# A change to a kernel

A Trainium2 kernel in raw Bass. Each change is traced through the code before it is run; then its result is given, and at the end why.

## The inputs

From the reference program:

~~~python
kernel_name = 'mk_adaln_d1_jaxref_r8_268de6'
~~~

The reference program's inputs, by name, type and shape:

~~~text
L0_attn_x: float32 [4, 512, 128]
L0_attn_norm_w: float32 [128]
L0_attn_in_w: float32 [512, 128]
L0_attn_in_b: float32 [512]
L0_attn_dwa_k: float32 [256, 1, 4]
L0_attn_dwa_b: float32 [256]
L0_attn_A: float32 [256, 16]
L0_attn_Bm: float32 [16, 256]
L0_attn_sym_k: float32 [256, 1, 9]
L0_attn_sym_b: float32 [256]
L0_attn_pw_w: float32 [256, 256]
L0_attn_pw_b: float32 [256]
L0_attn_ha_w: float32 [128, 256]
L0_attn_ha_b: float32 [128]
L0_attn_hb_w: float32 [128, 256]
L0_attn_hb_b: float32 [128]
L0_attn_fuse_w: float32 [256, 256]
L0_attn_fuse_b: float32 [256]
L0_attn_out_w: float32 [128, 256]
L0_attn_out_b: float32 [128]
L0_ffn_router_w: float32 [160, 128]
L0_ffn_expert_bias: float32 [160]
L0_ffn_w_gate: float32 [160, 64, 128]
L0_ffn_w_down: float32 [160, 128, 64]
L0_ffn_w_gate_shared: float32 [64, 128]
L0_ffn_w_down_shared: float32 [128, 64]
L0_c: float32 [4, 128]
L0_wmod: float32 [128, 768]
~~~

## The kernel

This version passes the check below. Parts that the changes do not touch are left out, as marked.

~~~python
from contextlib import ExitStack
import concourse.bass as bass
from concourse import mybir
F32 = mybir.dt.float32
F16 = mybir.dt.float16
ALU = mybir.AluOpType
ACT = mybir.ActivationFunctionType
AX = mybir.AxisListType
P = 128
B, L, D = 4, 512, 128
DI = 2 * D
ML = DI // P
DS, DC = 16, 4
KS = 9
PADL = KS // 2
NT = L // P
E, TOPK, INTER = 160, 8, 64
ROUTED_SCALE = 2.5
PAIRS = E // 2
WS = 16.0
ES = 64.0
CS = 16.0
YS = CS * ES
DUOS = PAIRS // 2
ALL = B * DUOS
HOLD = 2
LAG = 4
SRING = 4
GRING = 3
CRING = 4
AHEAD = 3
WCOLS = 1024
# ... lines 33 to 38 stand in the diff
V = {}
_at = 0
for _n, _w in (("norm_w", 1), ("in_b", 4), ("dwa_b", ML), ("sym_b", ML), ("pw_b", ML),
               ("ha_b", 1), ("hb_b", 1), ("dwa_k", ML * DC), ("sym_k", ML * KS), ("A", ML * DS), ("BmT", ML * DS),
               ("cT", B)):
    V[_n] = (_at, _w)
    _at += _w
NV = _at
M = {}
# ... lines 48 to 51 left out
    _at += _w
NM = _at
C = {}
_at = 0
for _n, _w in (("id", P), ("ones2", P), ("isym", L)):
# ... lines 57 to 82 stand in the diff
    att(0, "square")
    setup(3)
    att(0, "rms")
    setup(4)
    att(0, "hi")
    att(0, "low")
# ... lines 89 to 117 stand in the diff
    att(0, "ya1")
    setup(8)
    att(1, "square")
    att(1, "rms")
    att(0, "yb0")
    att(0, "yb1")
    att(0, "gy0")
    att(0, "gy1")
    att(1, "hi")
    att(1, "low")
    att(0, "o0")
    att(0, "o1")
    att(1, "turn")
    att(0, "x2")
# ... lines 132 to 158 stand in the diff
    att(0, "sum")
    att(1, "silu0")
    att(0, "cT")
# ... lines 162 to 181 stand in the diff
        duo(ALL + d)
    end(B - 1)
def build(nc, x, vecs, mats, wmod_d, outT_d, consts, rows, frow_d, symT, rsgT, sdT, idf_c, w_d, out):
    rowd = nc.dram_tensor("rows_mod", (1, (B - 1) * MODC), F32, kind="Internal").ap()
    cd = nc.dram_tensor("combine", (B, E, L), F32, kind="Internal").ap()
    with ExitStack() as ctx:
# ... lines 188 to 191 left out
        bank = [ctx.enter_context(nc.psum_tensor(f"bank{i}", [P, 512], F32)) for i in range(8)]
        TB, A1, A2, A3, A4, U0, U1, Y = bank
        TBh = TB[:].bitcast(F16)
        U = (U0, U1)
        w32 = sb("w32", [P, (PIECES + SHIFT) * WCOLS])
# ... lines 197 to 199 left out
        idf = sb("idf", [P, P])
# ... lines 201 to 205 left out
        wc_h, wc_l = sb("wc_h", [P, KS * DI], F16), sb("wc_l", [P, KS * DI], F16)
# ... lines 207 to 214 left out
        wo = sb("wo", [P, ML, D])
# ... lines 216 to 220 left out
        inb2, nws = sb("inb2", [P, ML]), sb("nws", [P, 1])
# ... lines 222 to 224 left out
        res = sb("res", [P, B * NT, D])
        t1, h = sb("t1", [P, NT, D]), sb("h", [P, NT, D])
        h0 = sb("h0", [P, NT, D])
        hr_h, hr_l = sb("hr_h", [P, NT, D], F16), sb("hr_l", [P, NT, D], F16)
        hnT = sb("hnT", [P, 2, L + 2 * PADL], F16)
        attw = sb("attw", [P, KS * DI])
        s32 = attw[:, 0:1024].rearrange("p (m l) -> p m l", m=ML)
        gate = attw[:, 1024:2048].rearrange("p (m l) -> p m l", m=ML)
# ... lines 233 to 236 left out
        pr, key, cw = (sb(n, [P, NT, E]) for n in ("pr", "key", "cw"))
# ... lines 238 to 242 left out
        ve, rstd, nb, mhalf, eps5 = (sb(n, [P, B * NT]) for n in ("ve", "rstd", "nb", "mhalf", "eps5"))
        ms, mse, rms, ve2, rstd2, nb2, eps6 = (sb(n, [P, NT]) for n in ("ms", "mse", "rms", "ve2", "rstd2", "nb2", "eps6"))
# ... lines 245 to 266 left out
        def v(name, i=0, n=1):
            at = V[name][0] + i
            return vec[:, at:at + n]
        def m(name, i=0, n=None):
            at, w = M[name]
            return mat[:, at + i:at + (w if n is None else i + n)]
        def k(name, rows=P):
            at, w = C[name]
# ... lines 275 to 286 left out
        ld_w = [sem(f"ld_w{i}") for i in range(PIECES)]
# ... lines 288 to 293 left out
        def modr(c, j, n=NT):
            return mod[:, c:c + 1, j * D:(j + 1) * D].broadcast_to([P, n, D])
        def staged(i):
            return w32[:, (i + SHIFT) * WCOLS:(i + SHIFT + 1) * WCOLS]
        def high(i, at=0, n=WCOLS):
            return w16[:, i * 2 * WCOLS + at:i * 2 * WCOLS + at + n]
        def low(i, at=0, n=WCOLS):
            return w16[:, (i * 2 + 1) * WCOLS + at:(i * 2 + 1) * WCOLS + at + n]
        def pair(J, q, kind):
# ... lines 303 to 310 stand in the diff
        @block.sync
        def _(sp):
            sp.dma_start(vec[:], vecs).then_inc(s["ld_vec"], 16)
            xv = x.rearrange("b (n p) d -> b p n d", p=P)
            def load_chunk(c):
                sp.dma_start(res[:, c * NT:(c + 1) * NT], xv[c]).then_inc(s[f"x_in{c}"], 16)
            load_chunk(0)
            sp.dma_start(wmod, wmod_d).then_inc(s["ld_wmod"], 16)
            sp.dma_start(mat[:, 0:NM], mats).then_inc(s["ld_mat"], 16)
            sp.dma_start(symr, symT.broadcast_to([P, KS * DI])).then_inc(s["ld_sym"], 16)
            sp.dma_start(idf[:], idf_c).then_inc(s["ld_idf"], 16)
            sp.dma_start(cst[:], consts).then_inc(s["ld_cst"], 16)
            sp.dma_start(outT[:], outT_d.rearrange("p (m d) -> p m d", m=ML)).then_inc(s["ld_outT"], 16)
            sp.dma_start(brow[:], rows.broadcast_to([P, E + D])).then_inc(s["ld_rows"], 16)
            sp.dma_start(frow, frow_d).then_inc(s["ld_frow"], 16)
            for c in range(1, B):
# ... lines 327 to 341 stand in the diff
                    sp.wait_ge(s["c_out"], 32 * (c + 1))
                if J >= CRING:
                    sp.wait_ge(s["gm"], J - CRING + 1)
                else:
                    sp.wait_ge(s["fold3"], 1)
                    sp.wait_ge(s["fold2"], 1)
                    sp.wait_ge(s["wb_ps"], 1)
                of = cd[c, 4 * d:4 * d + 4, :].rearrange("(h q) t -> h (q t)", h=2).rearrange("(o h) k -> o h k", o=1)
                sp.dma_start(cr[J % CRING], of.broadcast_to([INTER, 2, 2 * L]))\
                    .then_inc(ld_c[J % CRING], 16)
            def att(c, n):
                if n == "zmv":
                    if c:
                        sp.wait_ge(s["y_ps"], 2 * c)
                    else:
                        sp.wait_ge(s["zs_zero"], 1)
                        sp.wait_ge(s["zs_one"], 1)
                    sp.wait_ge(s["zh_set"], c + 1)
                    sp.wait_ge(s["zl_set"], c + 1)
                    for q in range(DC):
                        w = slice(32 * q, 32 * q + DS)
                        sp.dma_start(zs[w], zp[w, :, q:q + L]).then_inc(s["z_mv"], 16)
                elif n == "c_out":
                    sp.wait_ge(s["cT_set"], 2 * c + 1)
                    sp.dma_start(cd[c, 0:P, :], cT0[:]).then_inc(s["c_out"], 16)
                    sp.wait_ge(s["cT_set"], 2 * c + 2)
                    sp.dma_start(cd[c, P:E, :], cT1[:]).then_inc(s["c_out"], 16)
            def duo(J):
                if J == 0:
                    for i in range(AHEAD):
                        load(i)
                if J + AHEAD < ALL:
                    load(J + AHEAD)
# ... lines 375 to 381 stand in the diff
            g = nc.gpsimd
            g.memset(hnT[:, :, 0:PADL], 0.0).then_inc(s["pads"], 1)
            g.memset(hnT[:, :, PADL + L:], 0.0).then_inc(s["pads"], 1)
            g.memset(mhalf[:], -0.5).then_inc(s["eps_set"], 1)
            g.memset(eps5[:], 1e-5).then_inc(s["eps_set"], 1)
            g.memset(eps6[:], 1e-6).then_inc(s["eps_set"], 1)
            pool.wait_ge(s["eps_set"], 3)
            def setup(n):
                if n == 1:
                    pool.wait_ge(s["pool_zero"], 1)
                    g.memset(onec[:, DS:DS + 1], 1.0).then_inc(s["one_set"], 1)
                    pool.wait_ge(s["ld_vec"], 16)
                    for mm in range(ML):
                        for q in range(DC):
                            g.tensor_copy(bm4[:, mm, 32 * q:32 * q + DS], v("BmT", mm * DS, DS))
                        for q in (0, 32):
                            g.tensor_scalar(scol[:, mm, q:q + KS], v("sym_k", mm * KS, KS), v("in_b", ML + mm), None,
                                            ALU.mult)
                            g.tensor_copy(scol[:, mm, q + KS:q + KS + 1], v("sym_b", mm))
                        last = g.tensor_copy(a1[:, mm, 32:32 + DS], v("A", mm * DS, DS))
                    last.then_inc(s["bm_set"], 1)
                elif n == 2:
                    g.memset(zp[:, :, 0:1], 0.0).then_inc(s["pads"], 1)
                    g.memset(zp[:, :, L + 1:], 0.0).then_inc(s["pads"], 1)
                    g.memset(zs[:], 0.0).then_inc(s["zs_zero"], 1)
                    pool.wait_ge(s["zs_zero"], 1)
                    g.memset(zs[0:32, 0], WS).then_inc(s["zs_one"], 1)
            def att(c, n):
                if n == "stat":
                    w = slice(c * NT, (B if c else 1) * NT)
                    pool.wait_ge(s["aggr"], c + 1)
                    g.tensor_tensor(ve[:, w], mv[:, w, 1], eps5[:, w], ALU.add).then_inc(s["ve_set"], 1)
                    pool.wait_ge(s["ve_set"], c + 1)
                    g.tensor_tensor(rstd[:, w], ve[:, w], mhalf[:, w], ALU.pow).then_inc(s["rstd_set"], 1)
                elif n == "rms":
                    pool.wait_ge(s["sq_set"], c + 1)
                    g.tensor_tensor(mse[:], ms[:], eps6[:], ALU.add).then_inc(s["mse_set"], 1)
                    pool.wait_ge(s["mse_set"], c + 1)
                    g.tensor_tensor(rms[:], mse[:], mhalf[:, 0:NT], ALU.pow).then_inc(s["rms_set"], 1)
                elif n == "rstd2":
                    pool.wait_ge(s["aggr2"], c + 1)
                    g.tensor_tensor(ve2[:], mv2[:, :, 1], eps5[:, 0:NT], ALU.add).then_inc(s["ve2_set"], 1)
                    pool.wait_ge(s["ve2_set"], c + 1)
                    g.tensor_tensor(rstd2[:], ve2[:], mhalf[:, 0:NT], ALU.pow).then_inc(s["rstd2_set"], 1)
            walk(setup, att, nothing, nothing, nothing)
        @block.scalar
        def _(act):
# ... lines 429 to 438 left out
            def setup(n):
                if n == 0:
                    act.wait_ge(s["ld_vec"], 16)
                    a(scb, v("cT", 0, B).rearrange("p (b o) -> p b o", o=1).broadcast_to([P, B, P]), ACT.Silu)\
                        .then_inc(s["scb_set"], 1)
                    act.wait_ge(s["pool_zero"], 1)
                    for mm in range(ML):
                        for q in range(DC):
                            last = a(ak[:, mm, 32 * q:32 * q + DS], v("A", mm * DS, DS), ACT.Identity,
                                     scale=v("dwa_k", mm * DC + q))
                    last.then_inc(s["ak_set"], 1)
                    rows_of(0)
                elif n == 2:
                    act.wait_ge(s["row_ps"], 1)
                    a(row4[:, 0:512], A1[0:B], ACT.Copy)
                    a(row4[:, 512:MODC], A2[0:B, 0:MODC - 512], ACT.Copy).then_inc(s["row_half"], 1)
                elif n == 4:
                    taps_hi(0)
                    taps_hi(1)
                elif n == 5:
                    taps_hi(2)
                    act.wait_ge(s["sc_ps"], 1)
                    a(rsym[0:32], A3[0:32, 0:DI], ACT.Copy, scale=ES)
                    a(tmp_h[32:64, 0], A3[32:64, 0:DI], ACT.Copy, scale=ES).then_inc(s["sc_hi"], 1)
                    act.wait_ge(s["winf_set"], 2)
                    a(win_h[:], winf[:, 0:DI], ACT.Copy).then_inc(s["win_hi"], 1)
                    act.wait_ge(s["nws_set"], 2)
                    act.wait_ge(s["fold2"], 1)
                    a(wz_h[:], A4[:, 0:P], ACT.Identity, scale=nws[:, 0:1]).then_inc(s["wz_hi"], 1)
                elif n == 7:
                    act.wait_ge(s["fold3"], 1)
                    a(waf_h[:], Y[:, 0:DI], ACT.Copy, scale=ES / WS).then_inc(s["waf_hi"], 1)
                    act.wait_ge(s["wb_ps"], 1)
                    a(wb[:].rearrange("p m o -> p (m o)"), TB[:], ACT.Copy, scale=ES).then_inc(s["wb_set"], 1)
                elif n == 8:
                    act.wait_ge(s["ld_rows"], 16)
                    a(rrtr[0:32], ebias[0:32], ACT.Copy, scale=ES)
                    a(tmp_h[32:64, 2, 0:E], ebias[32:64], ACT.Copy, scale=ES).then_inc(s["rr_set"], 1)
                    act.wait_ge(s["ld_rsg"], 16)
                    a(rsg_h[:], rsg[:], ACT.Copy, scale=ES).then_inc(s["rsg_hi"], 1)
                    act.wait_ge(s["ld_sd"], 16)
                    a(sdw[:], sdf[:], ACT.Copy, scale=YS).then_inc(s["sdw_set"], 1)
            def piece(i0, i1):
                for i in range(i0, i1):
                    act.wait_ge(ld_w[i], 16)
                    if i >= SHIFT:
# ... lines 485 to 498 stand in the diff
                    if c:
                        act.wait_ge(s["hnT_ps"], c)
                    for t in range(NT):
                        last = a(hr_h[:, t, :], h[:, t, :], ACT.Square, scale=D ** -0.5, accum_out=ms[:, t:t + 1])
                    last.then_inc(s["sq_set"], 1)
                elif n == "hi":
                    act.wait_ge(s["rms_set"], c + 1)
                    for t in range(NT):
                        a(hr_h[:, t, :], h[:, t, :], ACT.Identity, scale=rms[:, t:t + 1]).then_inc(s["hr_hi"], 1)
                elif n == "zh":
# ... lines 509 to 514 left out
                    a(zp[:, 0, 1:L + 1], A4[:], ACT.Identity, bias=zb[:, 0:1]).then_inc(s["zh_set"], 1)
                elif n == "hnT":
# ... lines 517 to 520 left out
                    a(hnT[:, :, PADL:PADL + L], TBh.rearrange("p (a l) -> p a l", a=2), ACT.Copy)\
                        .then_inc(s["hnT_set"], 1)
                elif n in ("silu0", "silu1"):
                    q = int(n[4])
                    if c:
# ... lines 526 to 545 stand in the diff
                elif n == "xh":
                    b = c % 2
                    act.wait_ge(s["h2T_ps"], c + 1)
                    if c >= 2:
                        act.wait_ge(s["up_ps"], 2 * DUOS * (c - 1))
                    a(x_h[b][:], TB[:], ACT.Copy).then_inc(s["xh_set"], 1)
                elif n == "prob":
                    if c:
                        act.wait_ge(s["cw_set"], c)
                    for q in range(2):
                        act.wait_ge(s["lg_ps"], 2 * c + q + 1)
                        a(pr[:, 2 * q:2 * q + 2, :], (A4, A3)[q][:, 0:2 * E].rearrange("p (n e) -> p n e", n=2),
                          ACT.Sigmoid, scale=1.0 / ES).then_inc(s["pr_set"], 1)
                elif n == "ss":
# ... lines 560 to 562 left out
                    a(ss32[:], TB[0:INTER, :], ACT.Silu, scale=1.0 / ES).then_inc(s["ss_set"], 1)
                elif n == "cT_sb":
                    if c:
                        act.wait_ge(s["c_out"], 32 * c)
                    act.wait_ge(s["cT_ps"], 2 * c + 1)
                    a(cT0[:], A4[:], ACT.Copy).then_inc(s["cT_set"], 1)
                    act.wait_ge(s["cT_ps"], 2 * c + 2)
                    a(cT1[:], A3[0:E - P, :], ACT.Copy).then_inc(s["cT_set"], 1)
            def duo(J):
                def silu(q):
                    act.wait_ge(s["up_ps"], 2 * J + q + 1)
                    a(sr[J % SRING][:, q * L:(q + 1) * L], U[q][:], ACT.Silu, scale=1.0 / ES).then_inc(s["s_done"], 1)
                if J < ALL:
                    if J >= SRING:
                        act.wait_ge(s["lo_set"], J - SRING + 1)
# ... lines 578 to 586 stand in the diff
                    if n >= GRING:
                        act.wait_ge(s["dn_ps"], n - GRING + 1)
                    elif n == 0:
                        act.wait_ge(s["row_ps"], 1)
                        act.wait_ge(s["rr_set"], 2)
# ... lines 592 to 594 left out
            def evict(c):
                act.wait_ge(s["dn_ps"], (c + 1) * DUOS)
                act.wait_ge(s["gb_set"], 4)
                if c:
                    act.wait_ge(s["yT_ps"], c)
                a(yT[:], Y[:], ACT.Identity, scale=gbc[:, c:c + 1]).then_inc(s["y_set"], 1)
            def end(c):
# ... lines 602 to 605 left out
        def _(dve):
            e = nc.vector
            def gains(rw, mag, sgn, done):
                e.tensor_scalar(rw[:, 1, :], rw[:, 1, :], 1.0, None, ALU.add).then_inc(done, 1)
                e.tensor_scalar(rw[:, 4, :], rw[:, 4, :], 1.0, None, ALU.add).then_inc(done, 1)
                e.tensor_scalar(sgn, rw[:, 2, :], 0.0, 2.0, ALU.is_ge, ALU.mult).then_inc(done, 1)
                dve.wait_ge(done, 3)
                e.scalar_tensor_tensor(out=mag, in0=sgn, scalar=-1.0, in1=rw[:, 2, :], op0=ALU.add, op1=ALU.mult)\
                    .then_inc(done, 1)
                dve.wait_ge(done, 4)
                e.tensor_scalar(mag, mag, 0.25, None, ALU.max).then_inc(done, 1)
                dve.wait_ge(done, 5)
                e.scalar_tensor_tensor(out=rw[:, 2, :], in0=sgn, scalar=-1.0, in1=mag, op0=ALU.add, op1=ALU.mult)\
                    .then_inc(done, 1)
            def taps(q):
                return slice(q * KS * DI // SYMQ, (q + 1) * KS * DI // SYMQ)
            def sym(q):
                w = symr[:, taps(q)].rearrange("p (t o) -> p t o", o=DI)
                e.tensor_tensor(w, w, over(winf[:, DI:], KS // SYMQ), ALU.mult).then_inc(s["sym_set"], 1)
# ... lines 625 to 628 left out
            def setup(n):
# ... lines 630 to 685 left out
            def gates():
                dve.wait_ge(s["gb_ps"], 1)
                e.tensor_scalar(gbs[:], TB[:, 0:B], 0.0, 2.0, ALU.is_ge, ALU.mult).then_inc(s["gb_set"], 1)
# ... lines 689 to 692 left out
                e.tensor_scalar(gbm[:], gbm[:], 0.25, 1.0 / YS, ALU.max, ALU.mult).then_inc(s["gb_set"], 1)
# ... lines 694 to 701 left out
            def att(c, n):
                tiles = slice(c * NT, c * NT + NT)
                xc = res[:, tiles, :]
                if n == "stat":
                    all_ = range(c, B if c else 1)
                    w = slice(c * NT, (all_[-1] + 1) * NT)
                    for i in all_:
                        dve.wait_ge(s[f"x_in{i}"], 16)
                        for t in range(i * NT, i * NT + NT):
                            last = e.bn_stats(st[:, t, :], res[:, t, :])
# ... lines 712 to 715 left out
                    last.then_inc(s["aggr"], 1)
                elif n == "nb":
                    w = slice(c * NT, (B if c else 1) * NT)
                    dve.wait_ge(s["rstd_set"], c + 1)
                    e.scalar_tensor_tensor(out=nb[:, w], in0=mv[:, w, 0], scalar=-1.0, in1=rstd[:, w], op0=ALU.mult,
# ... lines 721 to 741 stand in the diff
                    e.tensor_tensor(xc, t1[:], xc, ALU.add).then_inc(s["gx_set"], 1)
                    dve.wait_ge(s["gx_set"], c + 1)
                    dve.wait_ge(s["gob_set"], c + 1)
                    e.tensor_tensor(xc, over(gob[:], NT), xc, ALU.add).then_inc(s["base_set"], 1)
                elif n == "low":
                    if c:
                        dve.wait_ge(s["hnT_ps"], c)
                    for t in range(NT):
                        dve.wait_ge(s["hr_hi"], c * NT + t + 1)
                        last = e.scalar_tensor_tensor(out=hr_l[:, t, :], in0=h[:, t, :], scalar=rms[:, t:t + 1],
                                                      in1=hr_h[:, t, :], op0=ALU.mult, op1=ALU.subtract)
                    last.then_inc(s["hr_lo"], 1)
                elif n == "wo":
# ... lines 755 to 758 left out
                    e.scalar_tensor_tensor(out=wo[:], in0=outT[:], scalar=0.5 / ES, in1=modr(c, 2, ML),
                                           op0=ALU.mult, op1=ALU.mult).then_inc(s["wo_set"], 1)
                    dve.wait_ge(s["ld_rows"], 16)
                    if c:
                        dve.wait_ge(s["base_set"], c)
                    e.tensor_tensor(gob[:], outb, mod[:, c, 2 * D:3 * D], ALU.mult).then_inc(s["gob_set"], 1)
                elif n == "zl":
# ... lines 766 to 768 left out
                    e.scalar_tensor_tensor(out=zp[:, 1, 1:L + 1], in0=A4[:], scalar=zb[:, 0:1], in1=zp[:, 0, 1:L + 1],
                                           op0=ALU.add, op1=ALU.subtract).then_inc(s["zl_set"], 1)
                elif n in ("gy0", "gy1"):
                    q = int(n[2])
                    dve.wait_ge(s["gate_set"], c * ML + q + 1)
                    dve.wait_ge(s["y_ps"], c * ML + q + 1)
                    e.scalar_tensor_tensor(out=gate[:, q, :], in0=gate[:, q, :], scalar=1.0, in1=(A1, A2)[q][:],
                                           op0=ALU.add, op1=ALU.mult).then_inc(s["gy_set"], 1)
                elif n == "x2":
                    dve.wait_ge(s["o_ps"], 2 * c + 2)
                    dve.wait_ge(s["base_set"], c + 1)
                    e.tensor_tensor(xc, A3[:].rearrange("p (n d) -> p n d", d=D), xc, ALU.add).then_inc(s["x2_set"], 1)
                elif n == "bn":
                    dve.wait_ge(s["x2_set"], c + 1)
                    for t in range(NT):
                        last = e.bn_stats(st2[:, t, :], res[:, c * NT + t, :])
                    last.then_inc(s["stats2"], 1)
                    dve.wait_ge(s["stats2"], c + 1)
# ... lines 787 to 809 stand in the diff
                    if c >= 2:
                        dve.wait_ge(s["up_ps"], 2 * DUOS * (c - 1))
                    e.tensor_tensor(x_l[b][:], TB[:], x_h[b][:], ALU.subtract).then_inc(s["xl_set"], 1)
                elif n == "max":
                    if c == 0:
# ... lines 815 to 819 left out
                elif n == "swap":
# ... lines 821 to 824 left out
                elif n == "cw":
# ... lines 826 to 830 left out
                    e.tensor_reduce(sm[:], mx[:], AX.X, ALU.add).then_inc(s["sm_set"], 1)
                elif n == "sum":
                    dve.wait_ge(s["sm_set"], c + 1)
                    e.tensor_scalar(sme[:], sm[:], 1e-9, 1.0 / (ROUTED_SCALE * CS), ALU.add, ALU.mult).then_inc(s["sme_set"], 1)
# ... lines 835 to 838 left out
                    e.tensor_tensor(cw[:], cw[:], bc(rs[:], E), ALU.mult).then_inc(s["cn_set"], 1)
            def duo(J):
# ... lines 841 to 848 left out
            def end(c):
# ... lines 850 to 859 left out
        def _(pe):
            mm = nc.tensor.matmul
            turn = nc.tensor.transpose
            def split(dst, lhs, rhs, start=True, stop=True):
                (lh, ll), (rh, rl) = lhs, rhs
                mm(dst, lh, rh, start=start, stop=False)
                mm(dst, ll, rh, start=False, stop=False)
                return mm(dst, lh, rl, start=False, stop=stop)
# ... lines 868 to 870 left out
            def setup(n):
                if n == 0:
                    pe.wait_ge(s["ld_wmod"], 16)
                    pe.wait_ge(s["scb_set"], 1)
                    rows_of(0)
                    mm(TB[:, 0:B], wmod[:, MODC:], scb[:, :, 0]).then_inc(s["gb_ps"], 1)
                    mm(A1[0:B, :], scb[:, :, 0], wmod[:, 0:512])
                    mm(A2[0:B, 0:MODC - 512], scb[:, :, 0], wmod[:, 512:MODC]).then_inc(s["row_ps"], 1)
                elif n == 2:
                    pe.wait_ge(s["ld_mat"], 16)
                    pe.wait_ge(s["bm_set"], 1)
                    for q in range(ML):
                        mm(Y[:, 0:P], m("haT", q * P, P), bm4[:, q, :], start=(q == 0), stop=(q == ML - 1))
                    for q in range(ML):
                        mm(Y[:, P:P + DI], m("hbT", q * P, P), m("pw", q * DI, DI), start=(q == 0), stop=(q == ML - 1))
                    for q in range(ML):
                        last = mm(Y[:, 384:385], m("hbT", q * P, P), v("pw_b", q), start=(q == 0), stop=(q == ML - 1))
                    last.then_inc(s["fold1"], 1)
                    pe.wait_ge(s["ak_set"], 1)
                    for q in range(ML):
                        mm(A4[:, 0:P], m("inv", q * D, D), ak[:, q, :], start=(q == 0), stop=(q == ML - 1))
                    for q in range(ML):
                        mm(A4[:, P:P + 1], ak[:, q, :], v("in_b", ML + q), start=(q == 0), stop=False)
                    for q in range(ML):
                        last = mm(A4[:, P:P + 1], a1[:, q, :], v("dwa_b", q), start=False, stop=(q == ML - 1))
                    last.then_inc(s["fold2"], 1)
                    pe.wait_ge(s["ld_idf"], 16)
                    for q in range(ML):
                        last = turn(A3[0:64, q * P:(q + 1) * P], scol[:, q, :], idf[:])
                    last.then_inc(s["sc_ps"], 1)
                elif n == 6:
                    pe.wait_ge(s["fold1_sb"], 1)
                    pe.wait_ge(s["one_set"], 1)
                    pe.wait_ge(s["ld_frow"], 16)
                    mm(Y[:, 0:DI], gmat, m("fuseT", 0, DI), start=True, stop=False)
                    mm(Y[:, 0:DI], byc, m("fuseT", 0, DI), start=False, stop=False)
                    mm(Y[:, 0:DI], jbc, m("fuseT", DI, DI), start=False, stop=False)
                    mm(Y[:, 0:DI], onec, frow, start=False, stop=True).then_inc(s["fold3"], 1)
                    pe.wait_ge(s["hnT_set"], 1)
                    for q in range(ML):
                        last = mm(TB[:, q * DI:(q + 1) * DI], qmat[:, q * P:(q + 1) * P], m("fuseT", DI, DI))
                    last.then_inc(s["wb_ps"], 1)
            def taps(q, k0, i0, i1, w_h, w_l, bk, start, ready):
                for i in range(i0, i1):
                    if ready and i % (KS // SYMQ) == 0:
                        pe.wait_ge(s["wc_lo"], i // (KS // SYMQ) + 1)
                    w = slice(i * DI + q * P, i * DI + (q + 1) * P)
                    split(bk[:], (w_h[:, w], w_l[:, w]),
                          (hnT[:, 0, i + k0:i + k0 + L], hnT[:, 1, i + k0:i + k0 + L]),
                          start=start and i == i0, stop=False)
            def att(c, n):
                if n == "turn":
                    pe.wait_ge(s["ld_cst"], 16)
                    pe.wait_ge(s["hr_lo"], c + 1)
                    if c == 0:
# ... lines 926 to 953 stand in the diff
                    split(A4[:], (wz_h[:], wz_l[:]), (hnT[:, 0, PADL:PADL + L], hnT[:, 1, PADL:PADL + L])).then_inc(s["z_ps"], 1)
                elif n == "gate":
                    if c:
                        pe.wait_ge(s["cT_set"], 2 * c)
                    else:
                        pe.wait_ge(s["win_lo"], 1)
                    pe.wait_ge(s["zl_set"], c + 1)
                    for q in range(ML):
                        w = slice(q * P, (q + 1) * P)
                        split((A3, A4)[q][:], (win_h[:, w], win_l[:, w]),
                              (hnT[:, 0, PADL:PADL + L], hnT[:, 1, PADL:PADL + L])).then_inc(s["gate_ps"], 1)
                elif n in ("ya0", "ya1"):
# ... lines 966 to 981 left out
                elif n in ("o0", "o1"):
                    if n == "o0":
                        pe.wait_ge(s["gy_set"], c * ML + ML)
                        pe.wait_ge(s["wo_set"], c + 1)
                    for t in (0, 1) if n == "o0" else (2, 3):
                        w = slice(t * P, (t + 1) * P)
                        for i in range(ML):
# ... lines 989 to 1004 stand in the diff
                        pe.wait_ge(s["rr_set"], 2)
                        pe.wait_ge(s["rsg_lo"], 1)
                    pe.wait_ge(s["xl_set"], c + 1)
                    pe.wait_ge(s["gate_set"], c * ML + ML)
                    pe.wait_ge(s["zl_set"], 2 if c == 0 else c + 1)
                    for t in range(NT):
# ... lines 1011 to 1013 left out
                        dst = (A4, A3)[t // 2][:, t % 2 * E:(t % 2 + 1) * E]
                        mm(dst, k("ones2", 64), rrtr[:], start=True, stop=False)
                        b = c % 2
                        last = split(dst, (x_h[b][:, w], x_l[b][:, w]), (rsg_h[:, 0:E], rsg_l[:, 0:E]), start=False)
                        if t % 2:
                            last.then_inc(s["lg_ps"], 1)
                elif n == "shup":
                    pe.wait_ge(s["xl_set"], c + 1)
                    b = c % 2
                    split(TB[0:INTER, :], (rsg_h[:, E:], rsg_l[:, E:]), (x_h[b][:], x_l[b][:])).then_inc(s["sh_ps"], 1)
# ... lines 1024 to 1032 left out
            def duo(J):
# ... lines 1034 to 1037 left out
                if J < ALL and J % DUOS == 0:
                    pe.wait_ge(s["xl_set"], J // DUOS + 1)
                for q in range(2):
                    if J < ALL:
# ... lines 1042 to 1046 left out
                        split(U[q][:], pair(J, q, 0), (x_h[b][:], x_l[b][:])).then_inc(s["up_ps"], 1)
                    if n >= 0 and d == 0 and q == 0:
# ... lines 1049 to 1053 left out
                        pe.wait_ge(s["ss_set"], c + 1)
                        mm(Y[:], sdw[:], ss32[:], start=True, stop=False).then_inc(s["sd_ps"], 1)
                    if n >= 0:
                        if q == 0:
                            pe.wait_ge(s["lo_set"], n + 1)
                            if c == 0 and d % (PER // 2) == 0:
                                pe.wait_ge(s["w_lo"], 2 * (d // (PER // 2)) + 2)
                        w_ = slice(q * L, (q + 1) * L)
                        last = split(Y[:], pair(n, q, 1), (gh[n % GRING][:, w_], gl[n % GRING][:, w_]), start=False,
                                     stop=(d == DUOS - 1 and q == 1))
                        if q:
# ... lines 1065 to 1074 stand in the diff
                    last = turn(TB[:, t * P:(t + 1) * P], yT[:, t * P:(t + 1) * P], idf[:])
                last.then_inc(s["yT_ps"], 1)
            walk(setup, att, nothing, duo, end)
_W = "L0_attn_"
_F = "L0_ffn_"
def kernel(**inputs):
# ... lines 1081 to 1083 left out
    a = {n: np.asarray(t) for n, t in inputs.items()}
    def blocks(t):
        return np.concatenate(np.split(t.reshape(t.shape[0], -1), t.shape[0] // P), 1)
    w = {n[len(_W):]: t for n, t in a.items() if n.startswith(_W)}
    f = {n[len(_F):]: t for n, t in a.items() if n.startswith(_F)}
# ... lines 1089 to 1122 left out
~~~

## The check

Each version is built for the chip and then run in the instruction-level simulator with its race detector on. The run must end, and the outputs must be finite and agree with the reference within bounds. A version can fail by a data race, a semaphore race, a deadlock, NaN or inf, wrong values, a read of memory that it has not written, or a refusal by the build. The simulator fills memory that was never written with NaN and refuses most reads of bytes that still belong to an earlier tile. The race detector takes semaphore waits and drains, with what follows from them, as order. Queue order serves between TensorE's matmuls and transposes, except in the row-tile case below; on another engine it does not order a compute instruction's write after an earlier compute instruction's read, whatever the distance. It also counts as data races, when nothing orders them, two engines on one PSUM bank and 32-partition quadrant, reads included; two matmuls from different row tiles of one tiling mode into one bank and quadrant; and two Pool instructions in which different Q7 cores both read or both write the same 16 partitions, the cores being counted from each operand's start partition. A wait on an engine's compute instruction covers its earlier compute instructions. Most reads of SBUF or PSUM bytes last written under another tensor's name are refused, padding included.

## Change 1, to the kernel above

~~~diff
--- before.py
+++ after.py
@@ -33,6 +33,7 @@
 PIECES = 2 * PAIRS * P // WCOLS
 PER = WCOLS // P
 SHIFT = 2
+EARLY = 8
 SYMQ = 3
 SPLIT = 6
 MODC = 5 * D
@@ -57,26 +58,28 @@
     C[_n] = (_at, _w)
     _at += _w
 NCST = _at
-FIRST = {
-    0: ("ya0", "silu1"), 1: ("ya1",), 2: ("gate",), 3: ("tanh", "yb0"), 4: ("yb1", "gy0"), 5: ("gy1", "wo"),
-    6: ("base0",), 7: ("o0", "base1"), 8: ("o1",), 9: ("x2",), 10: ("bn",),
-    11: ("rstd2",), 12: ("t2",), 13: ("h2m",), 14: ("h2a",), 16: ("turn2",), 17: ("table", "xh"), 18: ("xl",),
-    20: ("logit", "shup"), 21: ("prob", "ss"), 22: ("max",), 23: ("swap", "cw"), 24: ("sum",), 26: ("cT",), 27: ("cT_sb",), 28: ("c_out",),
+REST = {
+    0: ("z",), 1: ("zh",), 2: ("zl",), 3: ("zmv", "wo"), 4: ("gate", "base0"), 5: ("ya0", "tanh0", "base1"), 6: ("ya1", "tanh1"),
+    7: ("yb0",), 8: ("yb1", "gy0"), 9: ("gy1",), 11: ("o0",), 12: ("o1",), 13: ("x2",), 14: ("bn",), 15: ("rstd2",), 16: ("nb2",),
+    17: ("t2a",), 18: ("t2b",), 19: ("h2m",), 20: ("h2a",), 22: ("turn2",), 23: ("xh",), 24: ("xl",), 26: ("logit", "shup"),
+    27: ("prob",), 28: ("ss",), 29: ("max",), 30: ("swap",), 31: ("cw",), 32: ("sum",), 34: ("cT",), 35: ("cT_sb", "c_out"),
 }
-LATER = {
-    0: ("turn",), 1: ("hnT",), 2: ("z", "conv0a"), 3: ("zh", "conv0b"), 4: ("zl", "conv0c"), 5: ("zmv", "conv1a", "silu0"),
-    6: ("conv1b",), 7: ("conv1c",), 8: ("gate", "silu1"), 9: ("ya0", "tanh"), 10: ("ya1", "wo"), 11: ("yb0",),
-    12: ("yb1", "gy0"), 13: ("gy1", "base0"), 14: ("base1",), 15: ("o0",), 16: ("o1",), 17: ("x2",), 18: ("bn",),
-    19: ("rstd2",), 20: ("t2",), 21: ("h2m",), 22: ("h2a",), 24: ("turn2",), 25: ("table", "xh"), 26: ("xl",), 28: ("logit", "shup"),
-    29: ("prob", "ss"), 30: ("max",), 31: ("swap", "cw"), 32: ("sum",), 34: ("cT",), 35: ("cT_sb", "c_out"),
+FRONT = {
+    7: ("t1a",), 8: ("t1b",), 10: ("hm",), 11: ("ha",), 12: ("square",), 13: ("rms",), 15: ("hi",), 16: ("low",), 18: ("turn",),
+    19: ("hnT",), 30: ("silu0",), 37: ("silu1",),
 }
-NORM = {31: ("t1",), 32: ("hm",), 33: ("ha",), 34: ("square",), 35: ("rms",), 36: ("hi",), 37: ("low",)}
+TAPS = {20: 1, 21: 1, 22: 1, 23: 1, 24: 1, 25: 1, 27: 2, 28: 2, 29: 1, 30: 1, 31: 1, 32: 1, 33: 1, 34: 1, 35: 1, 36: 1}
+PIECE_AT = [round(1 + 2.6 * i) for i in range(PIECES - 6)]
+def front(d):
+    done = sum(n for at, n in TAPS.items() if at < d)
+    return FRONT.get(d, ()) + tuple(f"conv{i // KS}:{i % KS}:{i % KS + 1}" for i in range(done, done + TAPS.get(d, 0)))
 def walk(setup, att, piece, duo, end):
     setup(0)
     att(0, "stat")
     att(0, "nb")
     setup(1)
-    att(0, "t1")
+    att(0, "t1a")
+    att(0, "t1b")
     att(0, "hm")
     att(0, "ha")
     setup(2)
@@ -89,29 +92,32 @@
     att(0, "turn")
     att(0, "hnT")
     setup(5)
-    att(0, "conv0a")
+    att(0, "conv0:0:3")
     setup(6)
     att(0, "z")
     att(0, "zh")
     att(0, "zl")
     att(0, "zmv")
-    att(0, "conv0b")
+    setup(20)
+    att(0, "conv0:3:6")
     setup(7)
-    att(0, "conv0c")
+    att(0, "conv0:6:9")
     att(0, "silu0")
     att(0, "wo")
     att(0, "base0")
     att(0, "base1")
     att(1, "stat")
-    att(0, "conv1a")
-    att(0, "conv1b")
-    att(0, "conv1c")
+    att(0, "conv1:0:3")
+    att(0, "conv1:3:6")
+    att(0, "conv1:6:9")
     att(1, "nb")
     piece(0, 3)
     att(0, "silu1")
     att(0, "gate")
-    att(0, "tanh")
-    att(1, "t1")
+    att(0, "tanh0")
+    att(0, "tanh1")
+    att(1, "t1a")
+    att(1, "t1b")
     att(1, "hm")
     att(1, "ha")
     att(0, "ya0")
@@ -132,27 +138,29 @@
     att(1, "hnT")
     att(0, "bn")
     att(0, "rstd2")
+    att(0, "nb2")
     att(1, "z")
-    att(1, "conv0a")
-    att(1, "conv0b")
-    att(0, "t2")
+    att(1, "conv0:0:3")
+    att(1, "conv0:3:6")
+    att(0, "t2a")
+    att(0, "t2b")
     att(0, "h2m")
     att(0, "h2a")
     att(1, "zh")
     att(1, "zl")
     att(1, "zmv")
     piece(3, 4)
-    att(1, "conv0c")
+    att(1, "conv0:6:9")
     att(0, "turn2")
     att(0, "table")
     att(0, "xh")
     att(0, "xl")
-    att(1, "conv1a")
+    att(1, "conv1:0:3")
     att(0, "logit")
     att(0, "shup")
     att(0, "prob")
     att(0, "ss")
-    att(1, "conv1b")
+    att(1, "conv1:3:6")
     att(0, "max")
     att(0, "swap")
     att(0, "cw")
@@ -162,20 +170,22 @@
     att(0, "cT_sb")
     att(0, "c_out")
     piece(4, 6)
-    att(1, "conv1c")
+    att(1, "conv1:6:9")
+    att(1, "silu1")
     ready = 6
     for c in range(B):
-        plan = {0: FIRST, B - 1: {}}.get(c, LATER)
         for d in range(DUOS):
             duo(c * DUOS + d)
             if d == LAG and c:
                 end(c - 1)
-            for n in plan.get(d, ()):
-                att(c + 1, n)
+            if c + 1 < B and not (c == 0 and d < 4 and d != 3):
+                for n in REST.get(d, ()):
+                    if c or n != "zmv":
+                        att(c + 1, n)
             if c + 2 < B:
-                for n in NORM.get(d, ()):
+                for n in front(d):
                     att(c + 2, n)
-            if c == 0 and d % 2 == 1 and ready < PIECES:
+            if c == 0 and d in PIECE_AT:
                 piece(ready, ready + 1)
                 ready += 1
     for d in range(LAG):
@@ -303,8 +313,6 @@
             u = (J % DUOS) * 2 + q
             i, at = 2 * (u // PER) + kind, u % PER * P
             return high(i, at, P), low(i, at, P)
-        def HB(c):
-            return h if c else h0
         def nothing(*_):
             return None
         block = ctx.enter_context(nc.Block())
@@ -327,15 +335,19 @@
                 load_chunk(c)
             sp.dma_start(rsg[:], rsgT).then_inc(s["ld_rsg"], 16)
             sp.dma_start(sdf[:], sdT).then_inc(s["ld_sd"], 16)
-            for i in range(PIECES):
-                if i == 12:
+            def weights(i0, i1):
+                for i in range(i0, i1):
+                    sp.dma_start(staged(i), w_d[:, i * WCOLS:(i + 1) * WCOLS]).then_inc(ld_w[i], 16)
+            weights(0, EARLY)
+            def setup(n):
+                if n == 20:
                     sp.wait_ge(s["row_set"], 6)
                     sp.dma_start(rowd.rearrange("o (b j) -> (o b) j", b=B - 1), row4[1:B]).then_inc(s["row_out"], 16)
-                elif i == PIECES - 3:
+                    weights(EARLY, EARLY + 2)
                     sp.wait_ge(s["row_out"], 16)
                     sp.dma_start(mod[:, 1:B].rearrange("p b j -> p (b j)"), rowd.broadcast_to([P, (B - 1) * MODC]))\
                         .then_inc(s["ld_mod"], 16)
-                sp.dma_start(staged(i), w_d[:, i * WCOLS:(i + 1) * WCOLS]).then_inc(ld_w[i], 16)
+                    weights(EARLY + 2, PIECES)
             def load(J):
                 c, d = divmod(J, DUOS)
                 if d == 0:
@@ -375,7 +387,7 @@
             def end(c):
                 sp.wait_ge(s["fin"], c + 1)
                 sp.dma_start(ov[c], res[:, c * NT:(c + 1) * NT]).then_inc(s["out_st"], 16)
-            walk(nothing, att, nothing, duo, end)
+            walk(setup, att, nothing, duo, end)
             sp.wait_ge(s["out_st"], 16 * B)
         @block.gpsimd
         def _(pool):
@@ -485,14 +497,14 @@
                         act.wait_ge(s["w_lo"], i - SHIFT + 1)
                     a(high(i), staged(i), ACT.Copy, scale=ES).then_inc(s["w_hi"], 1)
             def att(c, n):
-                if n == "t1":
+                if n in ("t1a", "t1b"):
                     act.wait_ge(s["nb_set"], 1 + (c > 0))
-                    act.wait_ge(s["base_set"], 1 if c == 1 else c)
-                    if c >= 2:
-                        act.wait_ge(s["hm_set"], 2 * c)
-                    for t in range(NT):
+                    if c:
+                        act.wait_ge(s["u_set"], c)
+                        act.wait_ge(s["hr_lo"], c)
+                    for t in (0, 1) if n == "t1a" else (2, 3):
                         w = slice(c * NT + t, c * NT + t + 1)
-                        last = a(t1[:, t, :], res[:, c * NT + t, :], ACT.Identity, bias=nb[:, w], scale=rstd[:, w])
+                        last = a(h[:, t, :], res[:, c * NT + t, :], ACT.Identity, bias=nb[:, w], scale=rstd[:, w])
                     last.then_inc(s["t1_set"], 1)
                 elif n == "square":
                     act.wait_ge(s["hn_set"], c + 1)
@@ -526,20 +538,20 @@
                         act.wait_ge(s["y_ps"], 2 * c)
                     act.wait_ge(s["conv_ps"], c * ML + q + 1)
                     a(s32[:, q, :], (A1, A2)[q][:], ACT.Silu, scale=1.0 / ES).then_inc(s["s_set"], 1)
-                elif n == "tanh":
+                elif n in ("tanh0", "tanh1"):
+                    q = int(n[4])
                     if c:
                         act.wait_ge(s["o_ps"], 2 * c)
-                    for q in range(ML):
-                        act.wait_ge(s["gate_ps"], c * ML + q + 1)
-                        a(gate[:, q, :], (A3, A4)[q][:], ACT.Tanh, bias=inb2[:, q:q + 1], scale=0.5 / ES)\
-                            .then_inc(s["gate_set"], 1)
-                elif n == "t2":
+                    act.wait_ge(s["gate_ps"], c * ML + q + 1)
+                    a(gate[:, q, :], (A3, A4)[q][:], ACT.Tanh, bias=inb2[:, q:q + 1], scale=0.5 / ES)\
+                        .then_inc(s["gate_set"], 1)
+                elif n in ("t2a", "t2b"):
                     act.wait_ge(s["nb2_set"], c + 1)
                     act.wait_ge(s["base_set"], c + 1)
-                    if c == 0:
-                        act.wait_ge(s["h_set"], 2)
-                    for t in range(NT):
-                        a(t1[:, t, :], res[:, c * NT + t, :], ACT.Identity, bias=nb2[:, t:t + 1],
+                    if c:
+                        act.wait_ge(s["h2T_ps"], c)
+                    for t in (0, 1) if n == "t2a" else (2, 3):
+                        a(h0[:, t, :], res[:, c * NT + t, :], ACT.Identity, bias=nb2[:, t:t + 1],
                           scale=rstd2[:, t:t + 1]).then_inc(s["t2_set"], 1)
                 elif n == "table":
                     a(dum[:], v("cT"), ACT.Sigmoid).then_inc(s["table_set"], 1)
@@ -578,9 +590,9 @@
                     elif J == 0:
                         act.wait_ge(s["wb_ps"], 1)
                         act.wait_ge(s["win_lo"], 1)
+                    if J >= DUOS and J % DUOS == LAG:
+                        evict(J // DUOS - 1)
                     silu(0)
-                if J >= DUOS and J % DUOS == LAG:
-                    evict(J // DUOS - 1)
                 n = J - HOLD
                 if 0 <= n < ALL:
                     act.wait_ge(s["gm"], n + 1)
@@ -721,21 +733,14 @@
                                            op1=ALU.mult).then_inc(s["nb_set"], 1)
                 elif n == "hm":
                     mod_ready(c)
-                    dve.wait_ge(s["t1_set"], c + 1)
-                    if c == 1:
-                        dve.wait_ge(s["hr_lo"], 1)
-                        dve.wait_ge(s["hr_hi"], NT)
-                        dve.wait_ge(s["u_set"], 1)
-                    elif c:
-                        dve.wait_ge(s["h2T_ps"], c)
-                    e.tensor_tensor(h[:], t1[:], modr(c, 1), ALU.mult).then_inc(s["h_set"], 1)
+                    dve.wait_ge(s["t1_set"], 2 * c + 2)
+                    e.tensor_tensor(h[:], h[:], modr(c, 1), ALU.mult).then_inc(s["h_set"], 1)
                 elif n == "ha":
                     dve.wait_ge(s["h_set"], c + 1)
                     e.tensor_tensor(h[:], h[:], modr(c, 0), ALU.add).then_inc(s["hn_set"], 1)
                 elif n == "base0":
                     dve.wait_ge(s["hn_set"], c + 1)
-                    if c == 1:
-                        dve.wait_ge(s["hm_set"], 2)
+                    dve.wait_ge(s["gx_set"], c)
                     e.tensor_tensor(t1[:], h[:], modr(c, 2), ALU.mult).then_inc(s["u_set"], 1)
                 elif n == "base1":
                     dve.wait_ge(s["u_set"], c + 1)
@@ -787,23 +792,20 @@
                     for t in range(NT):
                         last = e.bn_aggr(mv2[:, t, :], st2[:, t, :])
                     last.then_inc(s["aggr2"], 1)
-                elif n == "rstd2":
+                elif n == "nb2":
                     dve.wait_ge(s["rstd2_set"], c + 1)
                     e.scalar_tensor_tensor(out=nb2[:], in0=mv2[:, :, 0], scalar=-1.0, in1=rstd2[:], op0=ALU.mult,
                                            op1=ALU.mult).then_inc(s["nb2_set"], 1)
                 elif n == "h2m":
-                    if c == 0:
-                        dve.wait_ge(s["hr_lo"], 2)
-                        dve.wait_ge(s["hr_hi"], 2 * NT)
                     for i in range(2):
                         w = slice(2 * i, 2 * i + 2)
                         dve.wait_ge(s["t2_set"], c * NT + 2 * i + 2)
-                        e.tensor_tensor(HB(c)[:, w], t1[:, w], modr(c, 4, 2), ALU.mult).then_inc(s["hm_set"], 1)
+                        e.tensor_tensor(h0[:, w], h0[:, w], modr(c, 4, 2), ALU.mult).then_inc(s["hm_set"], 1)
                 elif n == "h2a":
                     for i in range(2):
                         w = slice(2 * i, 2 * i + 2)
                         dve.wait_ge(s["hm_set"], 2 * c + i + 1)
-                        e.tensor_tensor(HB(c)[:, w], HB(c)[:, w], modr(c, 3, 2), ALU.add).then_inc(s["h2_set"], 1)
+                        e.tensor_tensor(h0[:, w], h0[:, w], modr(c, 3, 2), ALU.add).then_inc(s["h2_set"], 1)
                 elif n == "xl":
                     b = c % 2
                     dve.wait_ge(s["xh_set"], c + 1)
@@ -926,28 +928,30 @@
                         pe.wait_ge(s["gb_set"], 2)
                     elif c == 1:
                         pe.wait_ge(s["wb_set"], 1)
+                    elif c == 2:
+                        pe.wait_ge(s["ss_set"], 1)
                     else:
-                        pe.wait_ge(s["ss_set"], c)
+                        pe.wait_ge(s["fin"], c - 2)
                     for a, t_ in enumerate((hr_h, hr_l)):
                         for t in range(NT):
                             last = turn(TBh[:, a * L + t * P:a * L + (t + 1) * P], t_[:, t, :], k("id"))
                     last.then_inc(s["hnT_ps"], 1)
                 elif n[0:4] == "conv":
-                    q, i = int(n[4]), "abc".index(n[5])
+                    q, i0, i1 = (int(i) for i in n[4:].split(":"))
                     bk = (A1, A2)[q]
-                    if i == 0:
+                    if i0 == 0:
                         pe.wait_ge(s["hnT_set"], c + 1)
                         if c:
                             pe.wait_ge(s["gy_set"], 2 * (c - 1) + q + 1)
-                    taps(q, 0, 3 * i, 3 * i + 3, wc_h, wc_l, bk, i == 0, c + q == 0)
-                    if i == 2:
+                    taps(q, 0, i0, i1, wc_h, wc_l, bk, i0 == 0, c + q == 0)
+                    if i1 == KS:
                         if c + q == 0:
                             pe.wait_ge(s["sc_lo"], 1)
                         mm(bk[:], rsym[:, q * P:(q + 1) * P], k("isym", 64), start=False, stop=True).then_inc(s["conv_ps"], 1)
                 elif n == "z":
                     pe.wait_ge(s["hnT_set"], c + 1)
                     if c:
-                        pe.wait_ge(s["cT_set" if c > 1 else "gate_set"], 2 * (c - 1) if c > 1 else 2)
+                        pe.wait_ge(s["cT_set" if c > 1 else "gate_set"], 2 * c)
                     else:
                         pe.wait_ge(s["wz_lo"], 1)
                         pe.wait_ge(s["zb_set"], 1)
@@ -989,16 +993,14 @@
                             last = mm(A3[:, w], gate[:, i, w], wo[:, i, :], start=(i == 0), stop=(i == ML - 1))
                     last.then_inc(s["o_ps"], 1)
                 elif n == "turn2":
-                    if c == 0:
-                        pe.wait_ge(s["hnT_set"], 2)
-                    elif c == 1:
-                        pe.wait_ge(s["ss_set"], 1)
+                    if c + 1 < B:
+                        pe.wait_ge(s["hnT_set"], c + 2)
                     else:
                         pe.wait_ge(s["fin"], c - 1)
                     for t in range(NT):
                         if t % 2 == 0:
                             pe.wait_ge(s["h2_set"], 2 * c + t // 2 + 1)
-                        last = turn(TB[:, t * P:(t + 1) * P], HB(c)[:, t, :], idf[:])
+                        last = turn(TB[:, t * P:(t + 1) * P], h0[:, t, :], idf[:])
                     last.then_inc(s["h2T_ps"], 1)
                 elif n == "logit":
                     if c == 0:
@@ -1065,10 +1067,8 @@
                             last.then_inc(s["dn_ps"], 1)
             def end(c):
                 pe.wait_ge(s["y_set"], c + 1)
-                if c + 2 < B:
-                    pe.wait_ge(s["hnT_set"], c + 3)
-                elif c + 2 == B:
-                    pe.wait_ge(s["ss_set"], B)
+                if c + 1 < B:
+                    pe.wait_ge(s["ss_set"], c + 2)
                 else:
                     pe.wait_ge(s["fin"], c)
                 for t in range(NT):
~~~

### Trace

1. Hunks in diff order.
- `EARLY = 8` is added.
- `FIRST/LATER/NORM` become `REST/FRONT/TAPS/PIECE_AT`, with conv split into single taps (banks A1, A2).
- The prologue gains `setup(20)`, `nb2`, `t1a/b`, `t2a/b`, `tanh0/1`; `silu1` of chunk 1 moves in.
- The main loop is rewritten, and `HB` goes.
- The SP weight DMAs are split round `setup(20)`, and SP now walks `setup`.
- Act: `t1` writes `h` instead of `t1`; `t2` writes `h0`; tanh is split; `evict` moves before `silu(0)`.
- DVE: `hm` works in place on `h`, `h2m/h2a` work on `h0`, `base0` waits `gx_set`, and `rstd2` is renamed `nb2`.
- PE: new TB waits in `turn`, `turn2`, `end`; `z` waits `2 * c`; conv parses its tap range.

2. Schedule coverage. DUOS = 40. With c=0, d=0..2 skip REST and d=3 drops `zmv`, so chunk 1 loses z, zh, zl, zmv. All four stand in the prologue as `att(1, ...)`, as do conv0, conv1, silu0 and silu1. TAPS: d=20..25 give six taps, 27 gives two (8), 28 gives tap 8 of conv0 and tap 0 of conv1, and 29..36 give eight, 18 in all. conv0 ends at 28 before silu0 at 30; conv1 ends at 36 before silu1 at 37. `"conv1:0:1"[4:]` splits into 1, 0, 1. Nothing is lost or doubled, except `table`, which now runs once; no printed line waits on `table_set`.

3. Can a weight piece arrive too late? PIECE_AT is 1, 4, 6, 9, 11, 14, 17, 19, 22, 24, 27, 30, 32, 35: 14 distinct values for pieces 6..19. Up at d=4k uses piece 2k. At d=12 piece 6 is needed and 11 are ready; at d=36 piece 18 is needed and 20 are ready. Down for d=32 runs at J=36 and needs `w_lo` 18, again with 20 ready. No wait points at a later item.

4. `h` written by Act in `t1a`. Old readers for chunk c-1 are square and hi (Act), low and base0 (DVE). `act.wait_ge(s["u_set"], c)` covers base0; `act.wait_ge(s["hr_lo"], c)` covers low. Low waits on `hr_hi`, and hi waits on `rms_set`, which descends from `sq_set`, so Act's own earlier reads are covered by semaphores too. For c=2: t1a is at c=0, d=7, and base0(1) is at d=4, so `u_set` reaches 2. For c=3: base0(2) at c=1, d=4 gives 3. `hm` waits `t1_set` 2c+2, matching two increments per chunk.

5. `t1` is now written only by base0. Its last reader is base1(c-1), closed by `dve.wait_ge(s["gx_set"], c)`. Base1's write of `xc` comes after hm's `t1_set` wait, so Act's read of `res` is ordered.

6. `h0` shared by all chunks: does t2 overwrite it under turn2? `act.wait_ge(s["h2T_ps"], c)` is turn2(c-1) finishing, and that follows h2a through `h2_set`. `t2_set` gains four per chunk; h2m wants 4c+2 and 4c+4. h2a waits `hm_set` 2c+i+1. `nb2` is rewritten on DVE after h2m waited for t2, so Act's reads of it are past. Pool's rewrite of `rstd2` waits `aggr2`, which follows that same h2m.

7. Bank TB in issue order.
- turn(2), c=0 d=18, waits `ss_set` 1; the last TB reader is ss(0).
- hnT(2) is at d=19; turn2(1), d=22, waits `hnT_set` 3.
- xh/xl(1) read TB, then shup(1) and ss(1).
- end(0), c=1 d=4, waits `ss_set` 2.
- turn(3), d=18, waits `fin` 1, which is end(0); turn2(2) waits `hnT_set` 4.
- end(1) waits `ss_set` 3.
- turn2(3) at c=2 waits `fin` 2; end(2) waits `ss_set` 4; end(3) waits `fin` 3.

Every writer follows the latest reader. The Trainium skill's PSUM page says two engines on one bank and quadrant collide even on reads; these waits keep them apart.

8. Banks A3 and A4. z(2) runs at c=1 d=0 and waits `cT_set` 4, after cT_sb(1) at c=0 d=35. z(1) still waits `gate_set` 2. gate(1) waits `cT_set` 2, and logit(0) waits `zl_set` 2 with zl(1) ahead of it in the prologue. o0 waits `gy_set`, which follows both tanh reads.

9. Banks A1, A2 and hnT. conv0(2) at c=0 d=20 waits `gy_set` 3, met by gy0(1) at d=8; conv1(2) wants 4, met at d=9. Accumulation starts only at tap 0, so the split opens no second group in a bank. silu(2) waits `y_ps` 4, met by yb1(1). hnT's own waits are left out; gate(1) at d=4 is the last earlier reader of hnT and still follows z and conv on PE.

10. SP. Pieces 0..7 are issued first, then zmv(0), then the wait for `row_set` 6. piece(0,3) needs only early pieces. Each later piece is issued after at least the waits it had before: 8 and 9 follow `row_set`, and 10 on follow `row_out`, so an aliased staging region is guarded no less. Could SP and DVE block each other? zmv(0) needs zh/zl of chunk 0 and the `zs` memsets, none of which needs `ld_mod`. The lines raising `row_set` are left out; the gains block raises its semaphore to exactly 6, and nothing printed makes it depend on later SP work.

11. `evict` before `silu(0)`. At J=44 it wants `dn_ps` 40. gh(39) leaves Act at J=41, and down 39 on PE belongs to duo 43, before up 44. PE at 44 issues its up first, then the Y work that needs evict. The last evict is not at a J below ALL in either version (J stops at 163, while 164 would be next), so moving it inside `J < ALL` loses none. It closes without a cycle.

12. Weighing. No printed line leaves an access unordered or a wait unreachable. The riskiest new access is Act writing `h` in place of `t1`, closed by `act.wait_ge(s["hr_lo"], c)` with `u_set`. Left-out waits in hnT, ya and the DVE setup leave some doubt. The forecast is a pass.

Verdict before the run: it passes the check (chance of passing: 82 in 100).

### Result

The version passed the check. It also gave the right result on a Trainium2 chip.

## Why change 1 passed

A near version deadlocked:

~~~text
DeadlockException: Deadlock detected!
simulate(): machine quiescent with 44 timeline(s) still parked — deadlock:
  core 0 I-138: parked on SemWait { wait: SyncWait { sync_type: semaphore, id: 222, ant_name: Some("gm"), wait_mode: sem_ge_imm, wait_value: Some(6), wait_reg: None }, receive_overhead_ns: 0 }
  core 0 I-2449: parked on SemWait { wait: SyncWait { sync_type: semaphore, id: 189, ant_name: Some("gob_set"), wait_mode: sem_ge_imm, wait_value: Some(2), wait_reg: None }, receive_overhead_ns: 7 }
[cut]
~~~

From that version to this one:

~~~diff
--- before.py
+++ after.py
@@ -60,5 +60,5 @@
 NCST = _at
 REST = {
-    0: ("z",), 1: ("zh",), 2: ("zl",), 3: ("zmv", "base0"), 4: ("gate", "base1"), 5: ("ya0", "tanh0", "wo"), 6: ("ya1", "tanh1"),
+    0: ("z",), 1: ("zh",), 2: ("zl",), 3: ("zmv", "wo"), 4: ("gate", "base0"), 5: ("ya0", "tanh0", "base1"), 6: ("ya1", "tanh1"),
     7: ("yb0",), 8: ("yb1", "gy0"), 9: ("gy1",), 11: ("o0",), 12: ("o1",), 13: ("x2",), 14: ("bn",), 15: ("rstd2",), 16: ("nb2",),
     17: ("t2a",), 18: ("t2b",), 19: ("h2m",), 20: ("h2a",), 22: ("turn2",), 23: ("xh",), 24: ("xl",), 26: ("logit", "shup"),
@@ -69,5 +69,5 @@
     19: ("hnT",), 30: ("silu0",), 37: ("silu1",),
 }
-TAPS = {20: 1, 21: 1, 22: 1, 23: 1, 24: 1, 25: 1, 27: 2, 28: 2, 29: 1, 30: 1, 31: 1, 32: 1, 33: 1, 35: 1, 36: 1}
+TAPS = {20: 1, 21: 1, 22: 1, 23: 1, 24: 1, 25: 1, 27: 2, 28: 2, 29: 1, 30: 1, 31: 1, 32: 1, 33: 1, 34: 1, 35: 1, 36: 1}
 PIECE_AT = [round(1 + 2.6 * i) for i in range(PIECES - 6)]
 def front(d):
~~~

The place most easily broken is the order of `wo` and `base1` for chunks 1 to 3. `base1` stops the Vector queue at `dve.wait_ge(s["gob_set"], c + 1)`, and the only printed increment of `gob_set` is in `wo`, on that same queue. So `wo` must be issued first. Here the line `3: ("zmv", "wo"), 4: ("gate", "base0"), 5: ("ya0", "tanh0", "base1")` does that. Of the waits printed in `wo`, one is on `ld_rows`, a load that SP issues before its walk, and the other on `base_set` c, already raised by the previous chunk's `base1`; lines 755 to 758 are left out.

The near version had `base1` at 4 and `wo` at 5. Chunk 0 was safe, since the prologue calls `wo` before `base1`. For chunk 1, `gob_set` stood at 1 and the wait asked for 2: exactly the wait on which I-2449 is parked. I-138, parked on `gm` for value 6, is likely on another engine starved by the stopped Vector queue; the lines that raise `gm` are not printed. The rule follows from queue order: a wait cannot be met by a later instruction of its own in-order queue.

The near version's `TAPS` also summed to 17. It would have left tap 8 of conv1 unissued, so that `stop=True` matmul and its `conv_ps` increment would be missing for chunks 2 and 3 (not run). Here the sum is 18.

The trace in hindsight. The forecast was right. Step 2 came nearest to deciding it: it recounted 18 taps and the single coverage of each stage, which closes the near version's second fault. It did not test order within the new table. No step took up `gob_set` or placed `wo` before `base1`, though step 12 says "No printed line leaves an access unordered or a wait unreachable"; that conclusion holds, but this wait was not traced.

Step 3's J=36 and step 11's "duo 43" rest on the unprinted Tensor line that sets `n`; step 10 guesses that the gains block drives `row_set`. The pass settles the doubts over hnT, ya and the Vector setup for this check, and the chip run gave the right result.

To carry over. When a change re-tables the stages issued on one in-order queue, check for every wait whether its increment comes from that same queue and is issued earlier, and re-sum any table of split work to its full count.
